# A change to a kernel

A Trainium2 kernel in Tile for eight cores. Each change is traced through the code before it is run; then its result is given, and at the end why.

## The inputs

From the reference program:

~~~python
kernel_name = 'mk_conv_preact_d2_conv_nchw64_956b12'
_drawn_inputs = setup_float32
def setup_float32(seed: int = 0):
    np.random.seed(seed)
    _w = jnp.asarray
    def _rec_inputs():
        import jax
        import jax.numpy as jnp
        _gk = jax.random.key(0)
        x = -7.109e-05 + 0.9999 * jax.random.normal(jax.random.fold_in(_gk, 1), (16, 64, 256, 256), jnp.float32)
        return x
    x = _rec_inputs()
    def _L0_conv_setup():
        import jax, jax.numpy as jnp
        import numpy as np
        N_HEADS = 4
        key = jax.random.key(0)
        k1, k2, k3 = jax.random.split(key, 3)
        x = jax.random.normal(k1, (16, 64, 256, 256), dtype=jnp.float32)
        weight_re = jax.random.normal(k2, (4, 16, 16, 32, 17), dtype=jnp.float32) * 0.01
        weight_im = jax.random.normal(k3, (4, 16, 16, 32, 17), dtype=jnp.float32) * 0.01
        bias = jnp.zeros((64, 1, 1), dtype=jnp.float32)
        return {'x': x, 'weight_re': weight_re, 'weight_im': weight_im, 'bias': bias}
    _L0_conv_all = _L0_conv_setup()
    _L0_conv_in = {k: v for k, v in _L0_conv_all.items() if k in ('weight_re', 'weight_im', 'bias', )}
    del _L0_conv_all
    def _L1_conv_setup():
        import jax, jax.numpy as jnp
        import numpy as np
        B, C, H, W = (64, 64, 64, 64)
        EPS = 1e-05
        key = jax.random.key(0)
        k1, k2 = jax.random.split(key)
        xs = 0.5 * jax.random.normal(k1, (B, C - 1, H, W), dtype=jnp.float32)
        x0 = jnp.sqrt(1.0 + jnp.sum(xs * xs, axis=1, keepdims=True))
        x = jnp.concatenate([x0, xs], axis=1)
        gamma = 0.5 + jax.random.uniform(k2, (C - 1,), dtype=jnp.float32)
        beta = 0.05 * jax.random.normal(jax.random.fold_in(key, 7), (C - 1,), dtype=jnp.float32)
        return {'x': x, 'gamma': gamma, 'beta': beta}
    _L1_conv_all = _L1_conv_setup()
    _L1_conv_in = {k: v for k, v in _L1_conv_all.items() if k in ('gamma', 'beta', )}
    del _L1_conv_all
    return {
        "x": x,
        "L0_conv_weight_re": _L0_conv_in["weight_re"],
        "L0_conv_weight_im": _L0_conv_in["weight_im"],
        "L0_conv_bias": _L0_conv_in["bias"],
        "L1_conv_gamma": _L1_conv_in["gamma"],
        "L1_conv_beta": _L1_conv_in["beta"],
    }
def setup_float32(seed=0):
    import zlib
    import numpy as np
    out = dict(_drawn_inputs(seed))
    spreads = {'L0_conv_bias': (0.0, 0.1)}
    factors = {'L0_conv_weight_re': 6.432, 'L0_conv_weight_im': 6.292, 'L1_conv_beta': 2.694}
    for name, (base, spread) in spreads.items():
        noise = np.random.default_rng([zlib.crc32(name.encode()), seed]).standard_normal(out[name].shape)
        drawn = base * np.exp(spread * noise) if base else spread * noise
        out[name] = jnp.asarray(drawn.astype(out[name].dtype))
    for name, factor in factors.items():
        out[name] = (out[name] * factor).astype(out[name].dtype)
    return out
def setup_inputs():
    return {k: jnp.asarray(v).astype(jnp.bfloat16) for k, v in setup_float32(0).items()}
~~~

## The kernel

This version passes the check below. Parts that the changes do not touch are left out, as marked.

~~~python
from contextlib import ExitStack
import numpy as np
import ml_dtypes
import concourse.replica_groups as rg
from concourse import bass, mybir
from concourse.kernels.custom_comms.operand import get_peer_info
from concourse.libnrt import PhysicalAddress
ALL = [list(range(8))]
HW = 65536.0
BF = ml_dtypes.bfloat16
def input_shard_spec():
    r8 = ("core_a", "core_b", "hbm")
# ... lines 13 to 17 left out
def _consts():
# ... lines 19 to 28 left out
    G = np.zeros((128, 2, 2, 34))
# ... lines 30 to 35 left out
    Ez = np.zeros((128, 2, 2, 128))
# ... lines 37 to 77 left out
def kernel(tc, ins, outs):
    nc = tc.nc
    f32, bf = mybir.dt.float32, mybir.dt.bfloat16
    AF = mybir.ActivationFunctionType
    OP = mybir.AluOpType
    AX = mybir.AxisListType
    x, out = ins["x"], outs[0]
    wre, wim = ins["L0_conv_weight_re"], ins["L0_conv_weight_im"]
    bias, gamma, beta = ins["L0_conv_bias"], ins["L1_conv_gamma"], ins["L1_conv_beta"]
    pid = nc.sync.partition_id()
    act, tsc, stt = nc.scalar.activation, nc.vector.tensor_scalar, nc.vector.scalar_tensor_tensor
    tt, mm = nc.vector.tensor_tensor, nc.tensor.matmul
    fg_np, cb_np, mb_np, cf_np, tb_np = _consts()
    NCH = 16
    nc.scalar.preload_act_table_set("natural_log_exp_and_others")
    with ExitStack() as top, tc.sbuf_pool(name="keep", bufs=1) as keep, tc.sbuf_pool(name="xp", bufs=1) as xp:
        cb = keep.tile([128, 640], bf, name="cb")
        mb = keep.tile([34, 2, 256], bf, name="mb")
        idb = cb[:, 0:128]
        Ez = cb[:, 128:640].rearrange("p (i j m) -> p i j m", i=2, j=2)
# ... lines 98 to 104 stand in the diff
            return xt[b][c // 4][:, c % 4, :]
        def pix(ap):
            return ap.rearrange("c (p j) w -> p c (j w)", j=2)
        with tc.sbuf_pool(name="mid", bufs=1) as mid:
            wpool = ExitStack()
            wp = wpool.enter_context(tc.sbuf_pool(name="wp", bufs=1, side="right"))
            fg = wp.tile([128, 264], bf, name="fg")
            F = fg[:, 0:128].rearrange("p (j k) -> p j k", j=2)
            G = fg[:, 128:264].rearrange("p (a h k) -> p a h k", a=2, h=2)
# ... lines 114 to 118 left out
            biasT = mid.tile([128, 1], f32, name="biasT")
            gamT = mid.tile([128, 1], f32, name="gamT")
            betT = mid.tile([128, 1], f32, name="betT")
            onesb = mid.tile([128, 128], bf, name="onesb")
            bbN = mid.tile([1, 64], f32, name="bbN")
            tab = mid.tile([128, 188], bf, name="tab")
            eps = mid.tile([128, 1], f32, name="eps")
# ... lines 126 to 139 stand in the diff
                nc.scalar.dma_start(out=fg[:], in_=nc.inline_tensor(fg_np, name="fg_c")[:, :])
                for b in range(2):
                    for k in range(NCH):
                        if b == 1 and k == NCH - 1:
                            for h in range(0, 4, 2):
                                nc.sync.dma_start(out=xt[b][k][:, h : h + 2, :], in_=pix(x[b, 60 + h : 62 + h]))
                        else:
                            nc.sync.dma_start(out=xt[b][k][:], in_=pix(x[b, 4 * k : 4 * k + 4]))
# ... lines 148 to 191 left out
                for b in range(2):
                    for g in range(16):
# ... lines 194 to 210 left out
                        dst = Zt[b][:, :, :, 4 * g : 4 * g + 4]
                        src = z[:].rearrange("p i h k -> p h k i")
# ... lines 213 to 218 left out
                        for e in range(2):
                            pr = b * 32 + 2 * g + e
                            pc = xt[b][g][:, 2 * e : 2 * e + 2, :].rearrange("p c w -> p (c w)")
# ... lines 222 to 253 left out
                    act(out=r1b, in_=m1b[:, 1:2], func=AF.Exp, scale=-0.5)
                    act(out=m1b[:, 3:4], in_=m1b[:, 1:2], func=AF.Exp, scale=0.5)
                    tsc(
                        out=Xsb[:, :, 68 * b : 68 * b + 68].rearrange("p (h s) f -> p h s f", h=2),
                        in0=Xps[:, 2 * b : 2 * b + 2, 0:272].rearrange("p h (s f) -> p h s f", s=4),
                        scalar1=r1b, scalar2=None, op0=OP.mult,
                    )
                    stt(out=dc[:, b : b + 1], in0=m1b[:, 0:1], scalar=-HW, in1=sxb[:, 0:1], op0=OP.mult, op1=OP.add)
                    tsc(out=sxb[:, 2:3], in0=m1b[:, 3:4], scalar1=2.0, scalar2=None, op0=OP.mult)
# ... lines 263 to 281 stand in the diff
                    return ap.rearrange("p r b f -> p (r b) f")
                sxr, e2r, ir1, m1r = (
                    Xr[:, :, 68:76].rearrange("p r (b i) -> p r b i", b=2)[:, :, :, i] for i in range(4)
                )
                for kh in range(2):
                    cs = slice(34 * kh, 34 * kh + 34)
                    tt(
                        out=wq[:, :, :, cs], in0=xd[:, :, :, cs],
# ... lines 290 to 298 left out
                tsc(out=bt[:, 0:1], in0=biasT[:], scalar1=HW, scalar2=bm[:, 0:1], op0=OP.mult, op1=OP.mult)
                tt(out=bt[:, 1:2], in0=bt[:, 0:1], in1=biasT[:], op=OP.mult)
                tsc(out=bt[:, 3:4], in0=biasT[:], scalar1=2.0, scalar2=None, op0=OP.mult)
                tt(out=bt[:, 2:3], in0=bt[:, 3:4], in1=bm[:, 0:1], op=OP.mult)
                tsc(out=base[:, 0], in0=sxr, scalar1=bm[:, 0:1], scalar2=bt[:, 0:1], op0=OP.mult, op1=OP.add)
                tsc(out=base[:, 1], in0=sxr, scalar1=bt[:, 2:3], scalar2=bt[:, 1:2], op0=OP.mult, op1=OP.add)
                tsc(out=c2[:], in0=m1r, scalar1=bt[:, 3:4], scalar2=None, op0=OP.add)
                tsc(out=e2e[:], in0=e2r, scalar1=0.5 / HW, scalar2=None, op0=OP.mult)
# ... lines 307 to 313 stand in the diff
                    for kh in range(2):
                        yp = psB.tile([128, 16, 32], f32, name=f"yp{kh}")
                        for ky in range(17):
                            o = yp[:, ky, :] if ky < 16 else ye[kh][:]
                            o = o.rearrange("p (r b a) -> p r b a", r=8, b=2)
                            m = kh * 17 + ky
                            rx = xv[:, :, :, :, ky].rearrange("p r (b k) a -> p r b k a", b=2)[:, :, :, kh, :]
                            rq = Xq[:, :, :, :, ky].rearrange("p r (b k) a -> p r b k a", b=2)[:, :, :, kh, :]
# ... lines 322 to 327 left out
                        cs = slice(34 * kh, 34 * kh + 34)
                        tAk, Yk = tA[:, :, cs], flat16(Ys[:])[:, :, cs]
                        tt(
                            out=tAk, in0=Yk, in1=tab[:, 68 + 34 * kh : 102 + 34 * kh].unsqueeze(1).to_broadcast([128, 16, 34]),
                            op=OP.mult,
                        )
                        tt(out=tAk, in0=tAk, in1=flat16(wq[:])[:, :, cs], op=OP.add)
                        tt(out=tAk, in0=tAk, in1=Yk, op=OP.mult)
# ... lines 336 to 341 stand in the diff
                        Yr[:].rearrange("p r b f -> p r (b f)"), Ys[:].rearrange("p r b f -> p r (b f)"),
                        remote_sem=cc.sems[0], rearrange="R p S f -> S p R f",
                    )
                    cc.wait_inc(cc.sems[0], inc, acquire=[Yr[:]])
                tt(out=sa[:, 0, :], in0=sk[:, 0, :], in1=sk[:, 1, :], op=OP.add)
                with tc.collective(replica_groups=ALL, shared_outs=[sr[:]], sems=1) as cc:
                    inc = cc.remote_dma_broadcast_einops(
                        sr[:].rearrange("p r a b -> p r (a b)"), sa[:].rearrange("p a b -> p (a b)"),
                        remote_sem=cc.sems[0], repeat="R p f -> S p R f",
                    )
                    cc.wait_inc(cc.sems[0], inc, acquire=[sr[:]])
                k2 = top.enter_context(tc.sbuf_pool(name="k2", bufs=1, side="right", reuse_waits="tile"))
# ... lines 354 to 359 stand in the diff
                VT = pb.tile([34, 2, 32], bf, name="VT")
                S = pb.tile([128, 2, 16], f32, name="S")
                S12 = pb.tile([128, 2, 16], f32, name="S12")
                t1 = pb.tile([128, 16], f32, name="t1")
                t2_ = pb.tile([128, 16], f32, name="t2_")
                t3 = pb.tile([128, 16], f32, name="t3")
                junk = pb.tile([128, 16], f32, name="junk")
                mg = pb.tile([128, 16], f32, name="mg")
                r2 = pb.tile([128, 16], f32, name="r2")
# ... lines 369 to 409 stand in the diff
                        for e in range(4):
                            s_, kh = 2 * q + e // 2, e % 2
                            mm(yt[:, e, :], lhsT=Yr[:, s_, b, 34 * kh : 34 * kh + 34], rhs=idb, start=True, stop=True)
                        dst = YT[:, b, 8 * q : 8 * q + 8, :].rearrange("p k c -> p (k c)")
                        src = yt[:].rearrange("p e m -> p (e m)")
                        if eng == "a":
                            act(out=dst, in_=src, func=AF.Copy)
                        else:
# ... lines 418 to 462 stand in the diff
                    def p_coef(b):
                        nc.gpsimd.tensor_tensor(out=ck_sb[:, b, :], in0=acc[:, b, :], in1=ut[:, b, :], op=OP.mult)
                    def p_w(b):
# ... lines 466 to 484 stand in the diff
                    tt(out=t2_[:], in0=bs[:, 1, :], in1=S[:, 0, :], op=OP.add)
# ... lines 486 to 491 stand in the diff
                    tt(out=t3[:], in0=t3[:], in1=e2e[:].rearrange("p r b -> p (r b)"), op=OP.add)
                    act(out=t3[:], in_=t3[:], func=AF.Ln, bias=eps[:])
                    act(out=r2[:], in_=t3[:], func=AF.Exp, scale=-0.5)
                    stt(out=t1[:], in0=S12[:, 0, :], scalar=1.0 / HW, in1=mg[:], op0=OP.mult, op1=OP.subtract)
                    selh, sel0, sel1 = (tab[:, 137 + 16 * i : 153 + 16 * i] for i in range(3))
                    stt(out=junk[:], in0=mg[:], scalar=1.0, in1=selh, op0=OP.mult, op1=OP.mult, accum_out=nmg)
# ... lines 498 to 529 stand in the diff
                        tsc(out=am[:, b, :], in0=bm, scalar1=mus, scalar2=ro[:, b : b + 1], op0=OP.mult, op1=OP.mult)
                    tt(out=ab[:, 0:1], in0=vals[:, 0:1], in1=mgo, op=OP.mult)
                    tsc(out=ab[:, 2:4], in0=bm, scalar1=ab[:, 0:1], scalar2=None, op0=OP.mult)
                    tt(out=mu, in0=v[:, 0:1], in1=rmm, op=OP.mult)
                    tt(out=vals[:, 1:2], in0=gamT[:], in1=r2o, op=OP.mult)
                    tt(out=nmg, in0=nmg, in1=betT[:], op=OP.add)
                    stt(out=vals[:, 2:3], in0=vals[:, 1:2], scalar=-1.0, in1=nmg, op0=OP.mult, op1=OP.mult)
# ... lines 537 to 624 stand in the diff
            NR = 4
            slots = [[pd.tile([128, 2, 512], bf, name=f"sl{q}_{r}") for r in range(1, 8)] for q in range(NR)]
            order = list(range(4, 64)) + [1, 2, 3, 0]
            live = {}
            def d_front(b, h):
# ... lines 630 to 645 stand in the diff
                xi = ximg(b, c)
                if c:
                    stt(out=xi, in0=T[:], scalar=ksc[:], in1=xq[:], op0=OP.mult, op1=OP.add)
                    act(out=T[:], in_=T[:], func=AF.Square, scale=ksc[:], bias=brow[:, c : c + 1])
                    mm(ac[:], lhsT=idb, rhs=T[:], start=h == 0, stop=h == 62)
                else:
                    t = w_sb[:, b, :]
                    act(out=t, in_=ac[:], func=AF.Ln, bias=1.0)
                    act(out=t, in_=t, func=AF.Exp, scale=0.5)
                    tt(out=xi, in0=t, in1=xq[:], op=OP.add)
            acs = [psD.tile([128, 512], f32, name="ac", bufs=2) for b in range(2)]
# ... lines 657 to 672 stand in the diff
            rounds = []
            for b in range(2):
                for k in list(range(1, 16)) + [0]:
                    if b == 0 and k == 1:
                        rounds += [(b, k, 0, 1), (b, k, 1, 1), (b, k, 2, 2)]
                    else:
                        rounds += [(b, k, 0, 2), (b, k, 2, 2)]
            def store(src, gb, k, s0, ns):
                nc.sync.dma_start(out=pix(out[gb, 4 * k + s0 : 4 * k + s0 + ns]), in_=src)
            flat = [s[:] for q in slots for s in q]
            with tc.collective(replica_groups=ALL, shared_outs=flat, sems=8 * NR) as cc:
                rsem = [[cc.sems[q * 7 + r] for r in range(7)] for q in range(NR)]
                csem = [cc.sems[7 * NR + q] for q in range(NR)]
                comm = {mybir.EngineType.Pool, mybir.EngineType.SP}
                top.enter_context(tc.manual_schedule(engines=comm))
                for arm in tc.SwitchCoreId([mybir.EngineType.Pool, mybir.EngineType.SP], n=128):
# ... lines 689 to 692 left out
                    if r:
                        pi = get_peer_info(arm.pa, pa_of(0))
                        for n, (b, k, s0, ns) in enumerate(rounds):
                            q = n % NR
                            if n >= NR:
                                cc.wait_inc(csem[q], 1, block_collective=True)
                            cc.remote_dma(
                                slots[q][r - 1][:, 0:ns, :], xt[b][k][:, s0 : s0 + ns, :], remote_sem=rsem[q][r - 1],
# ... lines 701 to 703 left out
                    cc.wait_entry_barrier(synchronizes=flat)
                    back = [get_peer_info(arm.pa, pa_of(s)) for s in range(8)]
                    cnt = [bin(get_peer_info(pa_of(s), arm.pa).peer_dma_mask).count("1") if s else 0 for s in range(8)]
                    for n, (b, k, s0, ns) in enumerate(rounds):
                        q = n % NR
                        store(xt[b][k][:, s0 : s0 + ns, :], b, k, s0, ns)
                        for s in range(1, 8):
                            sl = slots[q][s - 1]
                            cc.wait_inc(rsem[q][s - 1], cnt[s], acquire=[sl[:]])
                            store(sl[:, 0:ns, :], 2 * s + b, k, s0, ns)
                            if n + NR < len(rounds):
                                pm = back[s].peer_dma_mask
                                cc.remote_sem_update(
# ... lines 717 to 719 left out
~~~

## The check

Each version is built for the chip and then run in the instruction-level simulator with its race detector on. The run must end, and the outputs must be finite and agree with the reference within bounds. A version can fail by a data race, a semaphore race, a deadlock, NaN or inf, wrong values, a read of memory that it has not written, or a refusal by the build. The simulator fills memory that was never written with NaN and refuses most reads of bytes that still belong to an earlier tile. Tile gives a tile its slot at its first write; tiles of one tag take their slots in the order in which the code first writes them, while other ready work may be reordered; a deadlock over slots is found when the kernel is built.

## Change 1, to the kernel above

~~~diff
--- before.py
+++ after.py
@@ -98,7 +98,7 @@
         rows = keep.tile([128, 3, 128], f32, name="rows")
         brow = keep.tile([128, 64], f32, name="brow")
         ones = keep.tile([128, 128], f32, name="ones")
-        dr = keep.tile([128, 8, 1], f32, name="dr")
+        dr = keep.tile([128, 8, 3], f32, name="dr")
         ksc = keep.tile([128, 1], f32, name="ksc")
         xt = [[xp.tile([128, 4, 512], bf, name=f"x{b}_{k}") for k in range(NCH)] for b in range(2)]
         def ximg(b, c):
@@ -126,14 +126,26 @@
             ssq = mid.tile([128, 64], f32, name="ssq")
             Xs = mid.tile([128, 8, 76], f32, name="Xs")
             Xr = mid.tile([128, 8, 76], f32, name="Xr")
+            DZ = mid.tile([128, 16, 512], bf, name="DZ")
             nc.vector.memset(ones[:], 1.0)
             nc.vector.memset(eps[:], 1e-5)
             nc.vector.memset(gamT[:], 1.0)
             nc.vector.memset(betT[:], 0.0)
             nc.vector.memset(onesb[:], 1.0)
             nc.vector.memset(brow[:], 0.0)
+            RING = 9
+            ring = [DZ[:, 2 * j : 2 * j + 2, :] for j in range(8)]
+            def mkD(u, eng):
+                src = xt[u // 16][u % 16][:].rearrange("p (c e) w -> p c e w", e=2)
+                dst = ring[u % RING]
+                for cs, op in ((((0, 1), OP.add), ((1, 2), OP.subtract)) if u % 16 == 0 else (((0, 2), OP.subtract),)):
+                    cs = slice(*cs)
+                    eng.tensor_tensor(out=dst[:, cs, :], in0=src[:, cs, 0, :], in1=src[:, cs, 1, :], op=op)
             with tc.sbuf_pool(name="pa", bufs=1) as pa, tc.psum_pool(name="psA", bufs=1) as psA:
-                Zt = [pa.tile([128, 2, 64, 64], bf, name=f"Zt{b}") for b in range(2)]
+                Zt = [
+                    DZ[:].rearrange("p a b -> p (a b)").rearrange("p (h k c) -> p h k c", h=2, k=64),
+                    pa.tile([128, 2, 64, 64], bf, name="Zt1")[:],
+                ]
                 scr = [pa.tile([128, 1024], bf, name=f"scr{i}") for i in range(2)]
                 Xps = psA.tile([128, 4, 512], f32, name="Xps")
                 cfb = pa.tile([128, 656], bf, name="cfb")
@@ -263,19 +275,25 @@
                     tsc(out=sxb[:, 3:4], in0=m1b[:, 0:1], scalar1=2.0, scalar2=None, op0=OP.mult)
                     tt(out=Xsb[0:64, 0, 68 * b : 68 * b + 1], in0=dc[0:64, b : b + 1], in1=r1[0:64, b : b + 1], op=OP.mult)
                     nc.vector.tensor_copy(out=Xs[:, :, 68 + 4 * b : 72 + 4 * b], in_=sxb.unsqueeze(1).to_broadcast([128, 8, 4]))
+            for u in range(3):
+                mkD(u, nc.gpsimd)
             with tc.collective(replica_groups=ALL, shared_outs=[Xr[:]], sems=1) as cc:
                 inc = cc.remote_dma_broadcast_einops(Xr[:], Xs[:], remote_sem=cc.sems[0], rearrange="R p S f -> S p R f")
                 cc.wait_inc(cc.sems[0], inc, acquire=[Xr[:]])
+            for u in range(3, 5):
+                mkD(u, nc.vector)
             with tc.sbuf_pool(name="pb", bufs=1, reuse_waits="tile") as pb:
+                pbs = ExitStack()
+                pbx = pbs.enter_context(tc.sbuf_pool(name="pbx", bufs=1, side="right", reuse_waits="tile"))
                 Xrb = Xr[:].bitcast(bf)
                 xd = Xrb[:, :, 0:136].rearrange("p r (b f) -> p r b f", b=2)
                 xv = Xrb[:, :, 0:136].rearrange("p r (g a y) -> p r g a y", g=4, a=2)
-                Xq = pb.tile([128, 8, 4, 2, 17], bf, name="Xq")
+                Xq = pbx.tile([128, 8, 4, 2, 17], bf, name="Xq")
                 tsc(out=Xq[:, :, :, 0, :], in0=xv[:, :, :, 1, :], scalar1=-1.0, scalar2=None, op0=OP.mult)
                 act(out=Xq[:, :, :, 1, :], in_=xv[:, :, :, 0, :], func=AF.Copy)
                 Ys = pb.tile([128, 8, 2, 68], bf, name="Ys")
                 Yr = pb.tile([128, 8, 2, 68], bf, name="Yr")
-                wq = pb.tile([128, 8, 2, 68], bf, name="wq")
+                wq = pbx.tile([128, 8, 2, 68], bf, name="wq")
                 def modes(t, i):
                     return t[:, 68 * i : 68 * i + 68].unsqueeze(1).unsqueeze(1).to_broadcast([128, 8, 2, 68])
                 def flat16(ap):
@@ -307,7 +325,7 @@
                 Wl = [w_[:].rearrange("p m g o -> p m (g o)") for w_ in Wb]
                 sa = pb.tile([128, 2, 16], f32, name="sa")
                 sr = pb.tile([128, 8, 2, 16], f32, name="sr")
-                tA = pb.tile([128, 16, 68], bf, name="tA")
+                tA = pbx.tile([128, 16, 68], bf, name="tA")
                 sk = pb.tile([128, 2, 16], f32, name="sk")
                 with tc.psum_pool(name="psB", bufs=1, reuse_waits="tile") as psB:
                     ye = [psB.tile([128, 32], f32, name=f"ye{kh}") for kh in range(2)]
@@ -336,6 +354,7 @@
                         nc.vector.tensor_reduce(out=sk[:, kh, :], in_=tAk, axis=AX.X, op=OP.add)
                         if kh == 0:
                             tsc(out=sa[:, 1, :], in0=flat16(Ys[:])[:, :, 0], scalar1=tab[:, 136:137], scalar2=None, op0=OP.mult)
+                pbs.close()
                 wpool.close()
                 with tc.collective(replica_groups=ALL, shared_outs=[Yr[:]], sems=1) as cc:
                     inc = cc.remote_dma_broadcast_einops(
@@ -354,6 +373,10 @@
                 YT = k2.tile([34, 2, 32, 64], bf, name="YT")
                 w_sb = k2.tile([128, 2, 512], f32, name="w_sb")
                 ck_sb = k2.tile([128, 2, 512], bf, name="ck_sb")
+                pcs = ExitStack()
+                pc = pcs.enter_context(tc.sbuf_pool(name="pc", bufs=1, side="right", reuse_waits="tile"))
+                ring.append(pc.tile([128, 2, 512], bf, name="D8")[:])
+                Tp = [k2.tile([128, 512], bf, name=f"Tp{i}") for i in range(2)]
                 cst = pb.tile([128, 8], f32, name="cst")
                 arow = pb.tile([128, 128], f32, name="arow")
                 arb = pb.tile([128, 128], bf, name="arb")
@@ -369,41 +392,42 @@
                 v = pb.tile([128, 16], f32, name="v")
                 mu, r2o, mgo, mus, sr2, nmg = (v[:, i : i + 1] for i in range(3, 9))
                 ro = v[:, 10:12]
-                rmm, irm = cst[:, 4:5], cst[:, 5:6]
+                rmm = cst[:, 4:5]
+                nc.gpsimd.memset(cst[:, 5:6], 2e-5 + 1e-10)
+                nc.gpsimd.memset(cst[:, 6:7], 1.0 + 1e-5)
                 vals = pb.tile([128, 4], f32, name="vals")
                 dgb = pb.tile([128, 128], bf, name="dgb")
-                dg = pb.tile([128, 3, 128], f32, name="dg")
+                dg = pc.tile([128, 3, 128], f32, name="dg")
                 ab = pb.tile([128, 4], f32, name="ab")
                 am = pb.tile([128, 2, 2], bf, name="am")
-                acc = pb.tile([128, 2, 512], f32, name="acc")
-                ut = pb.tile([128, 2, 512], f32, name="ut")
+                acc = pc.tile([128, 2, 512], f32, name="acc")
+                ut = pc.tile([128, 2, 512], f32, name="ut")
                 tm = pb.tile([128, 2, 512], f32, name="tm")
                 d2 = pb.tile([128, 4], f32, name="d2")
-                ds = pb.tile([128, 1], f32, name="ds")
                 E_ = mybir.EngineType
+                psX = top.enter_context(tc.psum_pool(name="psX", bufs=1, reuse_waits="tile"))
                 with tc.psum_pool(name="psC", bufs=1, reuse_waits="tile") as psC, tc.manual_schedule(
                     engines={E_.PE, E_.DVE, E_.Activation, E_.Pool}
                 ):
-                    sm = psC.tile([128, 64], f32, name="sm")
+                    sm = psC.tile([128, 128], f32, name="sm")
                     sp, mp, mq = sm[:, 0:32].rearrange("p (a b) -> p a b", a=2), sm[:, 32:36], sm[:, 36:40]
                     rp = psC.tile([128, 4, 128], f32, name="rp")
-                    al = [psC.tile([128, 512], f32, name=f"al{b}") for b in range(2)]
-                    va = psC.tile([34, 2, 16, 2], f32, name="va")
-                    def synth(pool, spool, lhs, nm, bufs=2):
+                    al_ = [psC.tile([128, 512], f32, name=f"al{b}") for b in range(2)]
+                    al1 = [al_[1][:, 0:256], rp[:, 0:2, :].rearrange("p a b -> p (a b)")]
+                    va = sm[0:34, 64:128].rearrange("p (b s h) -> p b s h", b=2, s=16)
+                    def synth(pool, spool, lhs, nm, bufs=2, vb=2):
                         vp = pool.tile([128, 256], f32, name=nm, bufs=bufs)
                         for i in range(2):
                             for part in range(2):
                                 o = i * 64 + part * 32
                                 mm(vp[o : o + 32, :], lhsT=lhs(i), rhs=mb[:, part, :], start=True, stop=True)
-                        vs = spool.tile([128, 256], bf, name="vs", bufs=2)
+                        vs = spool.tile([128, 256], bf, name="vs", bufs=vb)
                         act(out=vs[:], in_=vp[:], func=AF.Copy)
                         return vs
                     def addE(dst, vs, i, start, stop):
                         for j in range(2):
-                            mm(
-                                dst[:, 256 * j : 256 * j + 256], lhsT=Ez[:, i, j, :], rhs=vs[:], start=start,
-                                stop=stop and j == 1,
-                            )
+                            d_ = dst[j] if isinstance(dst, list) else dst[:, 256 * j : 256 * j + 256]
+                            mm(d_, lhsT=Ez[:, i, j, :], rhs=vs[:], start=start, stop=stop and (j == 1 or isinstance(dst, list)))
                     def spread(g, eng):
                         b, q = g // 4, g % 4
                         yt = psC.tile([34, 4, 128], f32, name="yt", bufs=2)
@@ -418,45 +442,39 @@
                             nc.vector.tensor_copy(out=dst, in_=src)
                     full = slice(0, 512)
                     halves = (slice(0, 256), slice(256, 512))
-                    ND = (16, 15)
-                    dls = [list(range(64 - n_, 64)) for n_ in ND]
-                    pls = [list(range(64 - n_)) for n_ in ND]
-                    def dve_acc(b, i):
-                        c = dls[b][i]
-                        sc = arow[:, 64 * b + c : 64 * b + c + 1]
-                        if i == 0:
-                            tsc(out=acc[:, b, :], in0=ximg(b, c), scalar1=sc, scalar2=None, op0=OP.mult)
-                        else:
-                            stt(out=acc[:, b, :], in0=ximg(b, c), scalar=sc, in1=acc[:, b, :], op0=OP.mult, op1=OP.add)
-                    def diag_act(b, c):
-                        da = pb.tile([128, 1, 128], bf, name="da", bufs=6)
-                        act(out=da[:, 0, :], in_=idb, func=AF.Copy, scale=arow[:, 64 * b + c : 64 * b + c + 1])
-                        return [(da, 0, c)]
-                    def diag_pool(b, cs):
-                        da = pb.tile([128, 4, 128], bf, name="dp", bufs=3)
-                        n = len(cs)
+                    def diag_act(b, q):
+                        da = pb.tile([128, 1, 128], bf, name="da", bufs=12)
+                        act(out=da[:, 0, :], in_=idb, func=AF.Copy, scale=arow[:, 64 * b + 2 * q : 64 * b + 2 * q + 1])
+                        return [(da, 0)]
+                    def diag_pool(b, q, n):
+                        da = pb.tile([128, 4, 128], bf, name="dp", bufs=5)
+                        ar = arb[:, 64 * b + 2 * q : 64 * b + 2 * (q + n)].rearrange("p (q e) -> p q e", e=2)[:, :, 0:1]
                         nc.gpsimd.tensor_tensor(
                             out=da[:, 0:n, :], in0=idb.unsqueeze(1).to_broadcast([128, n, 128]),
-                            in1=arb[:, 64 * b + cs[0] : 64 * b + cs[0] + n].unsqueeze(2).to_broadcast([128, n, 128]),
-                            op=OP.mult,
+                            in1=ar.to_broadcast([128, n, 128]), op=OP.mult,
                         )
-                        return [(da, e, c) for e, c in enumerate(cs)]
-                    started = [False, False]
-                    def pe_alpha(b, ds_):
-                        for da, s_, c in ds_:
-                            mm(al[b][:], lhsT=da[:, s_, :], rhs=ximg(b, c), start=not started[b], stop=False)
-                            started[b] = True
-                    def head(b, h):
-                        stt(out=tm[:, b, h], in0=al[b][:, h], scalar=cst[:, b : b + 1], in1=acc[:, b, h], op0=OP.add, op1=OP.add)
-                        tsc(out=tm[:, b, h], in0=tm[:, b, h], scalar1=cst[:, 6:7], scalar2=rmm, op0=OP.max, op1=OP.mult)
-                        stt(out=ut[:, b, h], in0=tm[:, b, h], scalar=2.0, in1=tm[:, b, h], op0=OP.add, op1=OP.mult)
+                        return [(da, e) for e in range(n)]
+                    def pe_alpha(b, q, dg_, hs=(0, 1)):
+                        (da, e), rhs = dg_, ring[(16 * b + q // 2) % RING][:, q % 2, :]
+                        if b == 0:
+                            mm(al_[0][:], lhsT=da[:, e, :], rhs=rhs, start=q == 0, stop=False)
+                            return
+                        for h in hs:
+                            mm(al1[h], lhsT=da[:, e, :], rhs=rhs[:, 256 * h : 256 * h + 256], start=q == 0, stop=False)
+                    def warm(n):
+                        w_ = psX.tile([128, 512], f32, name="xq", bufs=2)
+                        for _ in range(n):
+                            mm(w_[:], lhsT=idb, rhs=ximg(0, 0), start=True, stop=True)
+                    def head(b, src, h):
+                        act(out=tm[:, b, h], in_=src, func=AF.Relu, scale=rmm, bias=cst[:, b : b + 1])
+                        stt(out=ut[:, b, h], in0=tm[:, b, h], scalar=2.0 + 2e-5, in1=tm[:, b, h], op0=OP.add, op1=OP.mult)
                     def a_root(b, h):
-                        act(out=ut[:, b, h], in_=ut[:, b, h], func=AF.Ln)
+                        act(out=ut[:, b, h], in_=ut[:, b, h], func=AF.Ln, bias=cst[:, 5:6])
                         act(out=acc[:, b, h], in_=ut[:, b, h], func=AF.Exp, scale=0.5)
                     def v_sum(b, h):
                         tt(out=acc[:, b, h], in0=tm[:, b, h], in1=acc[:, b, h], op=OP.add)
                     def a_dist(b, h, i):
-                        act(out=acc[:, b, h], in_=acc[:, b, h], func=AF.Ln, bias=1.0)
+                        act(out=acc[:, b, h], in_=acc[:, b, h], func=AF.Ln, bias=cst[:, 6:7])
                         act(out=ck_sb[:, b, h], in_=acc[:, b, h], func=AF.Square, accum_out=d2[:, i : i + 1])
                     def a_rinv(b, h):
                         act(out=ut[:, b, h], in_=ut[:, b, h], func=AF.Exp, scale=-0.5)
@@ -466,19 +484,21 @@
                         g = nc.gpsimd
                         g.tensor_tensor(out=w_sb[:, b, :], in0=tm[:, b, :], in1=w_sb[:, b, :], op=OP.add)
                         g.tensor_scalar(
-                            out=w_sb[:, b, :], in0=w_sb[:, b, :], scalar1=1.0, scalar2=cst[:, 3:4], op0=OP.add, op1=OP.mult
+                            out=w_sb[:, b, :], in0=w_sb[:, b, :], scalar1=1.0 + 1e-5, scalar2=cst[:, 3:4], op0=OP.add, op1=OP.mult
                         )
                     def x00(b):
-                        x0p = psC.tile([128, 512], f32, name="x0p")
+                        x0p = psX.tile([128, 512], f32, name="xq", bufs=2)
                         mm(x0p[:], lhsT=idb, rhs=ximg(b, 0), start=True, stop=False)
-                        addE(x0p, vs0, b, False, True)
+                        addE(x0p, vs["x"], b, False, True)
                         act(
                             out=w_sb[:, b, :], in_=x0p[:], func=AF.Identity,
                             scale=rows[:, 0, 64 * b : 64 * b + 1], bias=rows[:, 1, 64 * b : 64 * b + 1],
                         )
-                    for g in range(4):
+                    for u in range(5, 8):
+                        mkD(u, nc.gpsimd)
+                    for g in range(5):
                         spread(g, "a")
-                    spread(4, "v")
+                    warm(3)
                     bs = base[:].rearrange("p a r b -> p a (r b)")
                     nc.vector.tensor_reduce(out=S[:], in_=sr[:].rearrange("p r a b -> p a b r"), axis=AX.X, op=OP.add)
                     tt(out=t1[:], in0=c2[:].rearrange("p r b -> p (r b)"), in1=S[:, 1, :], op=OP.mult)
@@ -486,6 +506,8 @@
                     tt(out=S12[:, 0, :], in0=bs[:, 0, :], in1=S[:, 1, :], op=OP.add)
                     tt(out=S12[:, 1, :], in0=t2_[:], in1=t1[:], op=OP.add)
                     mm(sm[:, 0:32], lhsT=P2, rhs=S12[:].rearrange("p a b -> p (a b)"), start=True, stop=True)
+                    warm(4)
+                    mkD(8, nc.vector)
                     tsc(out=mg[:], in0=sp[:, 0, :], scalar1=0.5 / HW, scalar2=None, op0=OP.mult)
                     tt(out=t2_[:], in0=mg[:], in1=mg[:], op=OP.mult)
                     stt(out=t3[:], in0=sp[:, 1, :], scalar=0.5 / HW, in1=t2_[:], op0=OP.mult, op1=OP.subtract)
@@ -498,32 +520,27 @@
                     tt(out=mgo, in0=biasT[:], in1=nmg, op=OP.subtract)
                     stt(out=junk[:], in0=t1[:], scalar=1.0, in1=r2[:], op0=OP.mult, op1=OP.mult, accum_out=v[:, 0:1])
                     mm(mp[:, 0:1], lhsT=H, rhs=v[:, 0:1], start=True, stop=True)
-                    spread(5, "a")
+                    warm(2)
                     stt(out=junk[:], in0=r2[:], scalar=1.0, in1=selh, op0=OP.mult, op1=OP.mult, accum_out=r2o)
                     tt(out=sr2, in0=r2o, in1=sgn, op=OP.mult)
                     stt(out=junk[:], in0=r2[:], scalar=1.0, in1=sel0, op0=OP.mult, op1=OP.mult, accum_out=ro[:, 0:1])
                     tt(out=vals[:, 0:1], in0=sr2, in1=mp[:, 0:1], op=OP.mult)
                     tsc(out=dgb[:], in0=idb, scalar1=vals[:, 0:1], scalar2=None, op0=OP.mult)
                     mm(rp[:, 3, :], lhsT=onesb[:], rhs=dgb[:], start=True, stop=True)
+                    warm(2)
                     nc.vector.tensor_copy(out=v[:, 0:1], in_=mp[:, 0:1])
                     tt(out=v[:, 1:2], in0=v[:, 0:1], in1=v[:, 0:1], op=OP.mult)
                     mm(mq[:, 1:2], lhsT=Sg, rhs=v[:, 1:2], start=True, stop=True)
                     nc.vector.tensor_copy(out=arow[:], in_=rp[:, 3, :])
                     act(out=arb[:], in_=rp[:, 3, :], func=AF.Copy)
-                    todo = [(b, c) for b in range(2) for c in pls[b]]
-                    pe_alpha(0, diag_act(0, pls[0][0]))
                     tsc(out=v[:, 2:3], in0=mq[:, 1:2], scalar1=1e-5, scalar2=None, op0=OP.max)
-                    pe_alpha(0, diag_act(0, pls[0][1]))
-                    dps = diag_pool(0, pls[0][6:10])
+                    dl = [diag_act(0, q)[0] for q in range(2)] + diag_pool(0, 2, 4)
+                    dls = [dl]
                     act(out=v[:, 2:3], in_=v[:, 2:3], func=AF.Ln)
                     act(out=rmm, in_=v[:, 2:3], func=AF.Exp, scale=-0.5)
-                    act(out=irm, in_=v[:, 2:3], func=AF.Exp, scale=0.5)
-                    for c in pls[0][2:6]:
-                        pe_alpha(0, diag_act(0, c))
-                    pe_alpha(0, dps)
-                    for i in range(2):
-                        for b in range(2):
-                            dve_acc(b, i)
+                    dl += [diag_act(0, q)[0] for q in range(6, 8)]
+                    for q in range(8):
+                        pe_alpha(0, q, dl[q])
                     tt(out=mus, in0=v[:, 0:1], in1=sgn, op=OP.mult)
                     stt(out=junk[:], in0=r2[:], scalar=1.0, in1=sel1, op0=OP.mult, op1=OP.mult, accum_out=ro[:, 1:2])
                     for b in range(2):
@@ -537,88 +554,99 @@
                     stt(out=vals[:, 3:4], in0=gamT[:], scalar=-1.0, in1=mu, op0=OP.mult, op1=OP.mult)
                     for i in range(3):
                         tsc(out=dg[:, i, :], in0=idf, scalar1=vals[:, i + 1 : i + 2], scalar2=None, op0=OP.mult)
-                    tsc(out=cst[:, 6:7], in0=irm, scalar1=1e-5, scalar2=None, op0=OP.mult)
-                    for i in range(2, 8):
-                        for b in range(2):
-                            dve_acc(b, i)
-                    k = 10
-                    seen = set()
-                    def once(name, cond):
-                        if cond and name not in seen:
-                            seen.add(name)
-                            return True
-                        return False
-                    while k < len(todo):
-                        b = todo[k][0]
-                        cs = [c for b_, c in todo[k : k + 4] if b_ == b]
-                        cs2 = [c for b_, c in todo[k + 4 : k + 6] if b_ == b] if len(cs) == 4 else []
-                        dps = diag_pool(b, cs)
-                        das = [diag_act(b, c) for c in cs2]
-                        pe_alpha(b, dps)
-                        for d in das:
-                            pe_alpha(b, d)
-                        k += len(cs) + len(cs2)
-                        if once("va", k >= 16):
-                            for b_ in range(2):
-                                for s_ in range(8):
-                                    for kh in range(2):
-                                        mm(
-                                            va[:, b_, 2 * s_ + kh, :], lhsT=Yr[:, s_, b_, 34 * kh : 34 * kh + 34],
-                                            rhs=am[:, b_, :], start=True, stop=True,
-                                        )
-                            nc.vector.tensor_copy(out=VT[:], in_=va[:].rearrange("p b s h -> p b (s h)"))
-                            mm(mq[:, 2:4], lhsT=ones[:], rhs=ab[:, 2:4], start=True, stop=True)
-                            mm(
-                                rp[:, 0:3, :].rearrange("p a b -> p (a b)"), lhsT=ones[:],
-                                rhs=dg[:].rearrange("p a b -> p (a b)"), start=True, stop=True,
-                            )
-                            act(out=rows[:], in_=rp[:, 0:3, :], func=AF.Copy)
-                            for b_ in range(2):
-                                tt(out=cst[:, b_ : b_ + 1], in0=mq[:, 2 + b_ : 3 + b_], in1=irm, op=OP.subtract)
-                            tsc(out=cst[:, 2:3], in0=rows[:, 2, 0:1], scalar1=-1.0, scalar2=1.0, op0=OP.mult, op1=OP.add)
-                            nc.vector.reciprocal(out=cst[:, 3:4], in_=cst[:, 2:3])
-                            for i in range(8, max(ND)):
-                                for b_ in range(2):
-                                    if i < ND[b_]:
-                                        dve_acc(b_, i)
-                        if once("yt", k >= 22):
-                            spread(6, "a")
-                        if once("yt2", k >= 28):
-                            spread(7, "a")
-                            nc.gpsimd.tensor_tensor(
-                                out=YT[0:1, :, 0, :], in0=YT[0:1, :, 0, :], in1=bbN[:].unsqueeze(1).to_broadcast([1, 2, 64]),
-                                op=OP.add,
-                            )
-                        if once("vsa", k >= 34):
-                            vsa = synth(psC, pb, lambda i: VT[:, i, :], "yt")
-                        if once("vs0", k >= 40):
-                            vs0 = synth(psC, pb, lambda i: YT[:, i, :, 0], "yt")
-                            x00(0)
-                        if once("al0", k >= len(pls[0])):
-                            addE(al[0], vsa, 0, False, True)
-                        if once("b0", k >= len(pls[0]) + 28):
-                            head(0, full)
-                            a_root(0, full)
-                            v_sum(0, full)
-                            a_dist(0, full, 0)
-                            a_rinv(0, full)
-                    addE(al[1], vsa, 1, False, True)
-                    p_coef(0)
-                    p_w(0)
-                    for h in halves:
-                        head(1, h)
-                        a_root(1, h)
-                    for i, h in enumerate(halves):
-                        v_sum(1, h)
-                        a_dist(1, h, 1 + i)
-                    nc.vector.tensor_reduce(out=ds[:], in_=d2[:, 0:3], axis=AX.X, op=OP.add)
+                    for u in range(9, 13):
+                        mkD(u, nc.vector)
+                    def diags(G):
+                        b, q = G // 4, 8 * (G % 4)
+                        if G in (5,):
+                            return diag_pool(b, q, 4) + diag_pool(b, q + 4, 4)
+                        return diag_pool(b, q, 4) + [diag_act(b, q + j)[0] for j in range(4, 8)]
+                    def step_va():
+                        for b_ in range(2):
+                            for s_ in range(8):
+                                for kh in range(2):
+                                    mm(
+                                        va[:, b_, 2 * s_ + kh, :], lhsT=Yr[:, s_, b_, 34 * kh : 34 * kh + 34],
+                                        rhs=am[:, b_, :], start=True, stop=True,
+                                    )
+                        nc.vector.tensor_copy(out=VT[:], in_=va.rearrange("p b s h -> p b (s h)"))
+                        mm(mq[:, 2:4], lhsT=ones[:], rhs=ab[:, 2:4], start=True, stop=True)
+                        mm(
+                            rp[:, 0:3, :].rearrange("p a b -> p (a b)"), lhsT=ones[:],
+                            rhs=dg[:].rearrange("p a b -> p (a b)"), start=True, stop=True,
+                        )
+                        act(out=rows[:], in_=rp[:, 0:3, :], func=AF.Copy)
+                    def step_cst():
+                        for b_ in range(2):
+                            tsc(out=cst[:, b_ : b_ + 1], in0=mq[:, 2 + b_ : 3 + b_], scalar1=rmm, scalar2=-1.0 - 1e-5, op0=OP.mult, op1=OP.add)
+                        tsc(out=cst[:, 2:3], in0=rows[:, 2, 0:1], scalar1=-1.0, scalar2=1.0, op0=OP.mult, op1=OP.add)
+                        nc.vector.reciprocal(out=cst[:, 3:4], in_=cst[:, 2:3])
+                    def step_bias():
+                        nc.gpsimd.tensor_tensor(
+                            out=YT[0:1, :, 0, :], in0=YT[0:1, :, 0, :], in1=bbN[:].unsqueeze(1).to_broadcast([1, 2, 64]),
+                            op=OP.add,
+                        )
+                    def x1_T0(b, c, i, vs_, pool, bufs, T):
+                        bc = 64 * b + c
+                        xq = pool.tile([128, 512], f32, name="xq", bufs=bufs)
+                        mm(xq[:], lhsT=idb, rhs=ximg(b, c), start=True, stop=False)
+                        addE(xq, vs_, i, False, True)
+                        if T is not None:
+                            act(out=T[:], in_=xq[:], func=AF.Identity, scale=rows[:, 0, bc : bc + 1], bias=rows[:, 1, bc : bc + 1])
+                        return xq
+                    def T_mid(b, c, T):
+                        bc = 64 * b + c
+                        stt(out=T[:], in0=w_sb[:, b, :], scalar=rows[:, 2, bc : bc + 1], in1=T[:], op0=OP.mult, op1=OP.add)
+                        tt(out=T[:], in0=T[:], in1=ck_sb[:, b, :], op=OP.mult)
+                    pre = []
+                    vs = {}
+                    steps = {
+                        4: [lambda: spread(5, "a")],
+                        6: [lambda: spread(6, "a")],
+                        7: [step_va],
+                        8: [lambda: spread(7, "a"), step_bias],
+                        9: [step_cst],
+                        11: [lambda: vs.update(a=synth(psC, pb, lambda i: VT[:, i, :], "yt", vb=3))],
+                        13: [lambda: vs.update(x=synth(psC, pb, lambda i: YT[:, i, :, 0], "yt", vb=3)), lambda: x00(0)],
+                        14: [lambda: x00(1)],
+                        15: [lambda: addE(al_[0], vs["a"], 0, False, True)],
+                        16: [lambda: head(0, al_[0][:], full), lambda: a_root(0, full)],
+                        18: [lambda: v_sum(0, full), lambda: a_dist(0, full, 0), lambda: a_rinv(0, full)],
+                        19: [lambda: vs.update(p=synth(psC, pb, lambda i: YT[:, 0, :, 4 + i], "yt", vb=3))],
+                        21: [lambda: pre.append(x1_T0(0, 4, 0, vs["p"], psX, 2, Tp[0]))],
+                        23: [lambda: pre.append(x1_T0(0, 5, 1, vs["p"], psX, 2, Tp[1])), lambda: p_coef(0), lambda: p_w(0)],
+                    }
+                    for G in range(8):
+                        if G < 7:
+                            dls.append(diags(G + 1))
+                        for j in range(4):
+                            u = 4 * G + j
+                            if u < 24 and u >= 4:
+                                for e in range(2):
+                                    pe_alpha(u // 16, 2 * (u % 16) + e, dls[G][2 * j + e])
+                            if u >= 4 and RING <= u + RING < 32:
+                                mkD(u + RING, nc.gpsimd if u + RING in (14, 22) else nc.vector)
+                            for f_ in steps.get(u, []):
+                                f_()
+                    for h in range(2):
+                        for q in range(16, 32):
+                            pe_alpha(1, q, dls[q // 8 + 4][q % 8], (h,))
+                        mm(al1[h], lhsT=Ez[:, 1, h, :], rhs=vs["a"][:], start=False, stop=True)
+                        head(1, al1[h], halves[h])
+                        a_root(1, halves[h])
+                        v_sum(1, halves[h])
+                        a_dist(1, halves[h], 1 + h)
                     with tc.collective(replica_groups=ALL, shared_outs=[dr[:]], sems=1) as cc:
-                        inc = cc.remote_dma_broadcast_einops(dr[:], ds[:], remote_sem=cc.sems[0], repeat="R p f -> S p R f")
+                        inc = cc.remote_dma_broadcast_einops(
+                            dr[:], d2[:, 0:3], remote_sem=cc.sems[0], repeat="R p f -> S p R f"
+                        )
                         cc.wait_inc(cc.sems[0], inc, acquire=[dr[:]])
-                    x00(1)
+                    for i in range(2):
+                        T_mid(0, 4 + i, Tp[i])
                     a_rinv(1, full)
                     p_coef(1)
                     p_w(1)
+                pcs.close()
         with tc.sbuf_pool(name="pd", bufs=1, reuse_waits="tile") as pd, tc.psum_pool(
             name="psD", bufs=1, reuse_waits="tile"
         ) as psD:
@@ -630,16 +658,12 @@
                 c, i = order[h], h % 2
                 if i == 0:
                     live["vs"] = synth(psD, pd, lambda ii: YT[:, b, :, order[h + ii]], "vp")
-                bc = 64 * b + c
-                xq = psD.tile([128, 512], f32, name="xq", bufs=4)
-                mm(xq[:], lhsT=idb, rhs=ximg(b, c), start=True, stop=False)
-                addE(xq, live["vs"], i, False, True)
                 T = None
                 if c:
-                    T = pd.tile([128, 512], bf, name="T", bufs=4)
-                    act(out=T[:], in_=xq[:], func=AF.Identity, scale=rows[:, 0, bc : bc + 1], bias=rows[:, 1, bc : bc + 1])
-                    stt(out=T[:], in0=w_sb[:, b, :], scalar=rows[:, 2, bc : bc + 1], in1=T[:], op0=OP.mult, op1=OP.add)
-                    tt(out=T[:], in0=T[:], in1=ck_sb[:, b, :], op=OP.mult)
+                    T = Tp[h % 4] if h % 4 < 2 else pd.tile([128, 512], bf, name="T", bufs=2)
+                xq = x1_T0(b, c, i, live["vs"], *((psX, 2) if h % 4 < 2 else (psD, 2)), T)
+                if c:
+                    T_mid(b, c, T)
                 return xq, T
             def d_back(b, h, ac, xq, T):
                 c = order[h]
@@ -657,16 +681,15 @@
             E_ = mybir.EngineType
             NPRE = 2
             with tc.manual_schedule(engines={E_.PE, E_.DVE, E_.Activation}):
-                pre = [d_front(0, h) for h in range(NPRE)]
-                mm(acs[1][:, 0:8], lhsT=ones[:], rhs=dr[:].rearrange("p r a -> p (r a)"), start=True, stop=True)
+                mm(acs[1][:, 0:24], lhsT=ones[:], rhs=dr[:].rearrange("p r a -> p (r a)"), start=True, stop=True)
                 kk_ = pd.tile([128, 2], f32, name="kk_")
-                nc.vector.tensor_reduce(out=kk_[:, 0:1], in_=acs[1][:, 0:8], axis=AX.X, op=OP.add)
+                nc.vector.tensor_reduce(out=kk_[:, 0:1], in_=acs[1][:, 0:24], axis=AX.X, op=OP.add)
                 act(out=kk_[:, 1:2], in_=kk_[:, 0:1], func=AF.Ln, scale=1.0 / (16.0 * HW))
                 act(out=kk_[:, 0:1], in_=kk_[:, 1:2], func=AF.Exp, scale=0.5)
                 tsc(out=kk_[:, 0:1], in0=kk_[:, 0:1], scalar1=1e-5, scalar2=None, op0=OP.add)
                 nc.vector.reciprocal(out=ksc[:], in_=kk_[:, 0:1])
                 for h in range(NPRE):
-                    d_back(0, h, acs[0], *pre[h])
+                    d_back(0, h, acs[0], pre[h], Tp[h])
             for b in range(2):
                 for h in range(NPRE if b == 0 else 0, 64):
                     d_back(b, h, acs[b], *d_front(b, h))
~~~

### Trace

1. Hunks in order.
- `dr` becomes [128, 8, 3].
- `mid` gains `DZ` (16384 B per partition), which `Zt[0]` now views. A ring of 8 views of `DZ`, with `RING = 9`, is filled by `mkD`.
- `mkD(0..2)` go to Pool and `mkD(3..4)` to DVE around the first collective. `Xq`, `wq`, `tA` move to a right-side pool `pbx`, closed before `wpool`.
- `pc`, on the right above `k2`, holds `D8`, `dg`, `acc`, `ut`. `k2` gains `Tp`.
- PSUM: `psX` (`xq`, bufs 2) sits outside `psC`. `va` moves into `sm`; half of `al1` moves into `rp`; `x0p` goes.
- Alpha is summed over 32 channel pairs instead of 64 channels. The clamp becomes a Relu. `irm` and `ds` go.
- The `d2[:, 0:3]` broadcast fills `dr`. The first two fronts move before the end of `pb`, using `x1_T0`, `T_mid`, `Tp`.

2. `DZ` as `Zt[0]`: "p (h k c)" with h=2, k=64, c=64 is 8192 elements, equal to 16·512. `dst = Zt[b][:, :, :, 4 * g : 4 * g + 4]` slices an AP for either b. `mkD(0)` overwrites these bytes after the `pa` block in program order, and both names are one tile, so its readers are tracked. Stage A holds the same total as before.

3. Ring arithmetic. Does any `mkD` overwrite a D still to be read, or come before its view exists?
- `mkD(0..7)` use the eight `DZ` views. `mkD(8)` uses `ring[8]`, appended before the psC block.
- `for q in range(8): pe_alpha(0, q, dl[q])` consumes u=0..3 and precedes `mkD(9..12)`, which refill slots 0..3.
- In the loop at u=4, PE reads `ring[4]`, then `mkD(13)` writes slot 4. At u=22, PE reads slot 4 and `mkD(31)` writes slot 4. At u=23 the condition 32 < 32 fails.
- The last loop reads q=16..31, so u=24..31, slots 6,7,8,0,1,2,3,4, each last written by that u. Closed.

4. Diagonals and slots. `dl` is 2 act + 4 pool, then `dl += ` two act, in q order 0..7; `dls=[dl]` shares the object. `dls[G][2*j+e]` matches q mod 8, and `dls[q // 8 + 4]` gives 6 and 7 for q=16..31.
- `da`, 12 slots: G0..G4 take 20. G3's four need G0's and G4's need G1's; G6's need G2's and G7's need G3's, all read by PE earlier.
- `dp`, 5 slots: G0..G4 take five, G5 takes two (freed by G0, G1), G6 needs G2's and G7 needs G3's.
No slot waits on a later instruction.

5. Is pairing legitimate? Only `arow[64b+2q]` is used, for x[2q]−x[2q+1], with an add for pair 0. `mg` is `sp*0.5/HW`, the mean of two members through `P2`, and `t1 = S12/HW - mg`. If the pair is adjacent, the two deviations are opposite and `r2` is equal, so `mp` is opposite within a pair. `sr2` carries `sgn`. An opposite sign on channel 0 makes its first two coefficients equal, which is the `u % 16 == 0` add. `P2` and `sgn` are built in omitted lines. The printed factor 0.5 agrees with pairs, and a duplicate-half reading would make `t1` vanish.

6. Clamp algebra. Old: u = max((al+acc+mq)·rmm − 1, 1e-5). New: tm = Relu(al·rmm + mq·rmm − 1 − 1e-5) = u − 1e-5. Then u(u+2) = (tm+2+2e-5)·tm + 2e-5 + 1e-10, which is the `2.0 + 2e-5` scalar and the Ln bias `cst[:,5]`. 1+u is handled by `cst[:,6]` = 1+1e-5 and by `p_w`'s `1.0 + 1e-5`. Columns 5 and 6 are memset by Pool beforehand; `rmm` stays column 4. The values agree, and the smallest Ln argument is 2e-5, positive.

7. PSUM count. psC: sm 1, rp 1, al 2, yt 2 = 6, plus psX 2 = 8. Stage D: vp 2, psD xq 2, ac 2, psX 2 = 8. It fits exactly.

8. Shared banks. The Trainium skill's PSUM page says a `first_mm` matmul clears the bits of the whole bank × quadrants. Does any open group share one?
- `sm`: every matmul there has start and stop, so nothing is mid-accumulation; cleared bits leave data alone. `va` 64 columns fit 64:128, h=2.
- `rp`: its row broadcast runs at u=7 and is read into `rows`. `al1[1]`, in columns 0:256 of that bank, starts at u=16.
- `al1[0]` and `al1[1]` lie in different banks, so `head(1, al1[0])` does not meet PE's writes to the other half. Engine pairs within `sm` or `rp` are within one tile, so they are serialized.
- `al_[0]` starts at q=0 and ends with `addE` at u=15, after q=31; `head(0, …)` follows at 16.

9. Schedule dependencies. All spreads are done by step 8, and `step_bias` follows. `vs["a"]` at 11 needs VT from 7. `x00` at 13 and 14 needs `rows` from 7. `head` at 16 needs `cst` from 9. `p_coef(0)` at 23 follows `a_rinv` at 18. `vs` has three tiles and three slots. psX `xq`: four warm tiles, x00 twice, then the two kept fronts; every earlier reader precedes. Fronts at h=2,3 take psD slots; h=4,5 take psX after `d_back(0, 0..1)`. Closed.

10. Fronts. `order[0], order[1]` are 4, 5, with i=0, 1 and `YT[:, 0, :, 4 + i]`: the same operands as before. `T_mid` runs after `p_coef(0)` and `p_w(0)` in program order. `Tp` lives in `k2`, beyond `pb`. Reuse of `Tp[0]` at h=4 comes after `d_back(0,0)`'s matmul. At c=0, h=63 gives `T=None`.

11. `dr`: columns 0, 1, 2 of `d2` are written by `a_dist` i=0, 1, 2; column 3 is not sent. "S p R f" has f=3, and the reduce covers 24 columns of `acs[1][:, 0:24]`.

12. Pools. Right side: wp, pbx; pbx closes first. Then k2, pc; `pcs.close()` ends before pd. `Tp` taken from `k2` after `pc` opened resembles `cb = keep.tile` after `xp` opened. `Xq`, `wq`, `tA` have no use after `pbs.close()`.

13. Space. Stage D: xp 131072 + keep 4736 (cb 1280, mb 1024, rows 1536, brow 256, ones 512, dr 96, ksc padded 32) + k2 16384 + slots 57344 + vs 1024 + T 2048 + kk_ 32 = 212640, under about 212,800; this is 64 B more than before. Stage C: right 16384 + 11776; left xp, keep, DZ 16384, and a pb whose printed tiles sum to about 22 KB, leaving about 10 KiB for the rest of `mid`, which is partly omitted. The total cannot be formed; a guess at the omitted tiles gives near 211 KB.

14. New operands. Pool's `mkD` and `diag_pool` touch SBUF only. Head's ScalarE Relu reads PSUM with [128,1] scale and bias. Broadcast [128,n,1] to [128,n,128] is formed legally.

15. No fault was followed to a failure. The riskiest access is the ring refill, closed by `pe_alpha` for u preceding `mkD(u + RING)`. What remains is the tight SBUF of stage C and the unseen `P2`. The forecast is that the version passes.

Verdict before the run: it passes the check (chance of passing: 81 in 100).

### Result

The version passed the check.

## Why change 1 passed

A near version was refused by the build:

~~~text
ValueError: Not enough space for pool "psD" with 14 kb per partition, max_allocated=0 in MemoryType.PSUM. There was 6 banks left
Pool allocated at kernel.py:649
~~~

From that version to this one:

~~~diff
--- before.py
+++ after.py
@@ -499,5 +499,5 @@
                     for g in range(5):
                         spread(g, "a")
-                    warm(4)
+                    warm(3)
                     bs = base[:].rearrange("p a r b -> p a (r b)")
                     nc.vector.tensor_reduce(out=S[:], in_=sr[:].rearrange("p r a b -> p a b r"), axis=AX.X, op=OP.add)
@@ -508,4 +508,5 @@
                     mm(sm[:, 0:32], lhsT=P2, rhs=S12[:].rearrange("p a b -> p (a b)"), start=True, stop=True)
                     warm(4)
+                    mkD(8, nc.vector)
                     tsc(out=mg[:], in0=sp[:, 0, :], scalar1=0.5 / HW, scalar2=None, op0=OP.mult)
                     tt(out=t2_[:], in0=mg[:], in1=mg[:], op=OP.mult)
@@ -661,5 +662,5 @@
                 if c:
                     T = Tp[h % 4] if h % 4 < 2 else pd.tile([128, 512], bf, name="T", bufs=2)
-                xq = x1_T0(b, c, i, live["vs"], *((psX, 2) if h % 5 < 2 else (psD, 3)), T)
+                xq = x1_T0(b, c, i, live["vs"], *((psX, 2) if h % 4 < 2 else (psD, 2)), T)
                 if c:
                     T_mid(b, c, T)
~~~

One place with no room to spare is PSUM in stage D; stage C, with `psC` and `psX`, fills eight banks too. `psX` is entered on `top`, so its two `xq` banks stay held while `psD` opens. A bank is 2 KiB per partition and there are eight (Trainium skill), so `psD` has six. The passing line `*((psX, 2) if h % 4 < 2 else (psD, 2))` gives `psD` two `vp`, two `xq` and two `ac` banks: 6, and 8 with `psX`.

The near version has `(psD, 3)`: 2 + 3 + 2 = 7 banks. That is the message's "14 kb per partition", against "6 banks left". The message states both figures, and the counts from the code agree with them. The two other hunks, `warm(4)` to `warm(3)` and the added `mkD(8, nc.vector)`, allocate no bank in `psD`.

The other risk, the nine-slot D ring, holds because the loop emits `pe_alpha` for u before `mkD(u + RING, ...)` rewrites the slot, and u=0..3 are read before `mkD(9..12)`. `mkD(8)` fills `ring[8]`, the `D8` tile, before u=8 reads it. Omitting that fill is not run on its own.

On a chip. No chip run of this version is shown, and a pass in the simulator leaves that open.

The trace in hindsight. The forecast was right. Step 7 decided it: "vp 2, psD xq 2, ac 2, psX 2 = 8" is exactly what the near version exceeds by one bank. Step 3 closed the ring, yet step 15 ranked that refill as riskiest, while the near version's refusal was over PSUM space.

Step 2 is false in "the same total as before": `Zt0`'s 16384 B only move to `DZ`, but `dr` goes from a padded 32 B to 96 B, so 64 B more.

Step 13's stage C total was a guess over left-out tiles, and step 5 rested on the left-out `P2`; the pass settles both doubts for the build and the simulator.

To carry over. When a PSUM pool is made to outlive its stage, add its banks to every pool opened later, taking each tag's `bufs` times its banks against eight.
